# A change to a kernel

A Trainium2 kernel in Tile. Each change is traced through the code before it is run; then its result is given, and at the end why.

## The inputs

From the reference program:

~~~python
kernel_name = 'mk_macaron_d2_jaxref_r8_47e290'
~~~

The reference program's inputs, by name, type and shape:

~~~text
L0_attn_x: float32 [2, 1024, 128]
L0_attn_W_qkv: float32 [384, 128]
L0_attn_b_qkv: float32 [384]
L0_ffn_Win: float32 [128, 64]
L0_ffn_bin_: float32 [64]
L0_ffn_W1: float32 [64, 16]
L0_ffn_b1: float32 [64, 16]
L0_ffn_W2: float32 [64, 16]
L0_ffn_b2: float32 [64]
L0_ffn_Wout: float32 [64, 128]
L0_ffn_bout: float32 [128]
L1_attn_Wi_f: float32 [772, 128]
L1_attn_conv_w_f: float32 [512, 1, 4]
L1_attn_conv_b_f: float32 [512]
L1_attn_dt_bias_f: float32 [4]
L1_attn_A_log_f: float32 [4]
L1_attn_D_f: float32 [4]
L1_attn_norm_w_f: float32 [256]
L1_attn_Wo_f: float32 [128, 256]
L1_attn_Wi_b: float32 [772, 128]
L1_attn_conv_w_b: float32 [512, 1, 4]
L1_attn_conv_b_b: float32 [512]
L1_attn_dt_bias_b: float32 [4]
L1_attn_A_log_b: float32 [4]
L1_attn_D_b: float32 [4]
L1_attn_norm_w_b: float32 [256]
L1_attn_Wo_b: float32 [128, 256]
L1_ffn_gate_w: float32 [8, 128]
L1_ffn_w1: float32 [8, 128, 448]
L1_ffn_w2: float32 [8, 448, 128]
L1_ffn_w3: float32 [8, 128, 448]
~~~

## The kernel

This version passes the check below. Parts that the changes do not touch are left out, as marked.

~~~python
import heapq
import math
from contextlib import ExitStack
from itertools import chain
import numpy as np
import concourse.bass as bass
import concourse.tile as tile
from concourse import mybir
F32 = mybir.dt.float32
F32R = mybir.dt.float32r
I32 = mybir.dt.int32
AF = mybir.ActivationFunctionType
ALU = mybir.AluOpType
AX = mybir.AxisListType
PSUM = bass.MemoryType.PSUM
DRAM = bass.MemoryType.DRAM
B, T, D = 2, 1024, 128
NB = T // 128
E, CAP = 8, 320
NSLOT = E * CAP
FBS = (128, 128, 128, 64)
YB = 107
EPS = 1e-5
SCALE = 1.0 / math.sqrt(8.0)
BOUND = 40.0
S1, S2, S3, S4, S5 = (0.0, 1.0), (0.0, 1.0), (0.0, 1.0), (0.0, 1.5), (0.0, 1.0)
LG = (0, 1, 1)
MP = (0, 0)
BB = dict(A="0", C="1", Q="0", T="2", R="2", Z="3", Y="4", M="567", X="567")
BC = dict(A="0", C="15", Q="6", T="0", R="2", Z="3", Y="47")
BD = dict(A="0", C="1", Q="0", T="2", R="2", Z="3", Y="4", M="567", X="567")
BE = dict(A="01", M="234567", X="234567")
def _bc(ap, shape):
    return ap.broadcast_to(shape)
def _drive(main, *others):
    streams = (main,) + others
    heap = [(t, i) for i, (t, _, _) in enumerate(streams)]
    heapq.heapify(heap)
    while heap:
        t, i = heapq.heappop(heap)
        _, c, g = streams[i]
        for d in g:
            heapq.heappush(heap, (t + c * d, i))
            break
        else:
            if i == 0:
                return
class Net:
    def __init__(self, ctx, tc, I, out, stages=6):
        self.tc, self.nc, self.I, self.out, self.stages = tc, tc.nc, I, out, stages
        ec = ctx.enter_context
        pool = lambda st, name, **k: st.enter_context(tc.tile_pool(name=name, bufs=1, reuse_waits="tile", **k))
        self.cst = ec(tc.tile_pool(name="cst", bufs=1))
        self.sm = ec(tc.tile_pool(name="sm", bufs=2))
        self.dr = ec(tc.tile_pool(name="dr", bufs=1, space=DRAM))
        self.wp = pool(ctx, "wp")
        k4 = pool(ctx, "k4")
        A = ExitStack()
        self.big = pool(A, "att")
        with ExitStack() as S:
            self.ps, self.k4 = pool(S, "psA", space=PSUM), pool(S, "k4A")
            self.phase(13, False, A="012", B="34567")
            self.setup()
            if stages > 1:
                self.attw()
            self.run(self.start(0))
            if stages == 1:
                self.run(self.start(1))
        self.k4 = k4
        if stages > 1:
            self.md = self.big2 = pool(A, "att2")
            with ExitStack() as S:
                self.ps = pool(S, "psB", space=PSUM)
                self.phase(7, True, A="0", B="0")
                self.prep(0, 0)
                self.guard(0)
                self.attn(0, self.start(1))
                self.prep(1, 0)
                self.guard(1)
                self.attn(1, self.early())
        A.close()
        P = ExitStack()
        self.ps = pool(P, "psC", space=PSUM)
        self.phase(7, False, A="0", B="1", M="4567", X="23")
        self.big, self.mw, self.md = pool(ctx, "rest"), pool(ctx, "mw"), pool(ctx, "mdB")
        if stages > 3:
            self.moew()
        self.lnact = True
        pre = self.moe_pre if stages > 3 else None
        if stages < 6:
            if stages > 2:
                self.run(self.ffn0(1, pre))
            self.tail()
            P.close()
            return
        banks = lambda **k: setattr(self, "banks", k)
        g1 = self.ffn0(1, pre)
        _drive((S1[0], S1[1], self.moe(0)), (0, 1, g1))
        self.run(g1)
        banks(**BB)
        self.lgpool = LG[0]
        self.mambaw()
        self.mulpool = MP[0]
        m0, m1 = self.mamba(0, pre), self.mamba(1, pre)
        _drive((S2[0], S2[1], self.moe(1)), (0, 1, m0))
        banks(**BC)
        self.lgpool = LG[1]
        _drive((0, 1, m0), (S3[0], S3[1], m1))
        banks(**BD)
        self.lgpool = LG[2]
        f0, f1 = (chain(self.moe(b), self.gather(b), self.store(b)) for b in range(B))
        _drive((0, 1, m1), (S4[0], S4[1], f0))
        banks(**BE)
        _drive((0, 1, f1), (S5[0], S5[1], f0))
        P.close()
    def tail(self):
        self.banks = BB
        if self.stages > 3:
            self.run(chain(self.moe(0), self.moe(1)))
        if self.stages > 4:
            self.mambaw()
        for b in range(B):
            if self.stages > 4:
                self.run(self.mamba(b))
            elif self.stages > 3:
                self.run(self.gather(b))
            self.run(self.store(b))
    def store(self, b):
        for i in range(NB):
            self.nc.sync.dma_start(self.out[b, i * 128 : (i + 1) * 128, :], self.x[b][:, i, :])
            yield 0.2
    def early(self):
        if self.stages > 2:
            yield from self.ffn0(0, self.moe_pre if self.stages > 3 else None)
    def phase(self, nt4, shadow, **banks):
        self.nt4, self.shadow, self.banks, self.turn = nt4, shadow, banks, {}
        self.lnact = self.mulpool = self.lgpool = False
    @staticmethod
    def run(gen):
        for _ in gen:
            pass
    def start(self, b):
        yield from self.ffn0(b)
        if self.stages > 1:
            yield from self.qkv(b)
    def pt(self, tag, shape, name):
        q = self.banks[tag]
        k = self.turn[q] = self.turn.get(q, -1) + 1
        return self.ps.tile(shape, F32, name=name, tag="p" + q[k % len(q)], bufs=1)
    def pA(self, shape, name):
        return self.pt("A", shape, name)
    def pB(self, shape, name):
        return self.pt("B", shape, name)
    def t4(self, shape, name, dt=F32):
        return self.k4.tile(shape, dt, name=name, tag="t4", bufs=self.nt4)
    def t1(self, shape, name, bufs, dt=F32, tag=None):
        return self.md.tile(shape, dt, name=name, tag=tag or name, bufs=bufs)
    def ts(self, shape, name, dt=F32):
        n = math.prod(shape[1:])
        tag = "ts1" if n == 1 else "ts16" if n <= 16 else "ts"
        return self.sm.tile(shape, dt, name=name, tag=tag, bufs={"ts1": 16, "ts16": 20, "ts": 18}[tag])
    def ctile(self, name, shape, dt=F32):
        return self.cst.tile(shape, dt, name=name, tag=name)
    def cload(self, name, q=None, pool=None):
        ap = self.I[name]
        t = (pool or self.cst).tile(list(ap.shape), F32, name="c_" + name, tag="c_" + name)
        (q or self.nc.sync).dma_start(t, ap)
        return t
    def setup(self):
        nc, I = self.nc, self.I
        self.x, self.rt, self.lnout, self.lnh, self.ms, self.xc, self.cnt, self.sc = [], {}, {}, {}, {}, {}, {}, {}
        for b in range(B):
            t = self.ctile(f"x{b}", [128, NB, D])
            for n in range(2):
                nc.sync.dma_start(
                    t[:, n * 4 : n * 4 + 4, :], I["x"][b, n * 512 : (n + 1) * 512].rearrange("(i p) d -> p i d", p=128)
                )
            self.x.append(t)
        c = self.cload("consts", nc.scalar)
        self.ident = c[:, 0:128]
# ... lines 181 to 191 left out
        fpk = self.wp.tile([128, 4, D], F32, name="fpk", tag="W2")
# ... lines 193 to 201 left out
        self.V = self.wp.tile([128, 8, D], F32, name="V", tag="W4")
# ... lines 203 to 222 left out
        self.Xd = [self.dr.tile([NSLOT, D], F32, name=f"Xd{b}", tag=f"Xd{b}") for b in range(B)]
        self.Yd = [self.dr.tile([NSLOT, D], F32, name=f"Yd{b}", tag=f"Yd{b}") for b in range(B)]
# ... lines 225 to 230 left out
        self.gate = self.cload("gate", nc.scalar)
    def mambaw(self):
        nc, I = self.nc, self.I
        self.wz = self.wp.tile([128, 512], F32, name="wz", tag="W2")
        nc.sync.dma_start(self.wz, I["wz"])
        nc.gpsimd.tensor_scalar(self.wz, self.wz, 0.5, 0.0, ALU.mult, ALU.add)
        self.wx = self.wp.tile([128, 2, 4, 128], F32, name="wx", tag="W4")
# ... lines 238 to 248 left out
        hb = self.mw.tile([128, 2, 8], F32, name="hb", tag="hb")
        nc.sync.dma_start(hb, I["headp"].partition_broadcast(128))
        self.dtb = hb[:, 0, :]
        self.Abc = self.mw.tile([128, 8], F32, name="Abc", tag="Abc")
# ... lines 253 to 255 left out
        self.Dg = self.mw.tile([128, 4, 128], F32, name="Dg", tag="Dg")
        for j in range(4):
            nc.gpsimd.tensor_scalar(self.Dg[:, j, :], self.ident, dc[:, j : j + 1], 0.0, ALU.mult, ALU.add)
        kr = self.mw.tile([128, 256], F32R, name="kr", tag="kr")
        kc = self.t4([128, 256], "kc")
        nc.sync.dma_start(kc, I["kmask"])
        nc.vector.tensor_copy(kr, kc)
        self.Kr = (kr[:, 0:128], kr[:, 128:256])
    def ln(self, b, h):
        nc = self.nc
        x = self.x[b]
        if self.lnh.get(b) is None:
            small = lambda name, w, n: self.sm.tile([128, NB] + w, F32, name=name, tag=name, bufs=n)
            self.lnh[b] = small("st", [6], 2), small("mv", [2], 3), small("ve", [], 3), small("rs", [], 3), small("nm", [], 3)
            self.lnout[b] = self.t4([128, NB, D], "xn"), self.t4([128, T], "xT")
            st, mv, ve, rs, nm = self.lnh[b]
        else:
            st, mv, ve, rs, nm = self.lnh[b]
            self.lnh[b] = None
        xn, xT = self.lnout[b]
        q = slice(h * 4, h * 4 + 4)
        for i in range(h * 4, h * 4 + 4):
            nc.vector.bn_stats(st[:, i, :], x[:, i, :])
            nc.vector.bn_aggr(mv[:, i, :], st[:, i, :])
        nc.vector.tensor_scalar(ve[:, q], mv[:, q, 1], EPS, None, ALU.add)
        nc.gpsimd.tensor_tensor(rs[:, q], ve[:, q], self.nhalf[:, q], ALU.pow)
        nc.vector.scalar_tensor_tensor(nm[:, q], mv[:, q, 0], -1.0, rs[:, q], ALU.mult, ALU.mult)
        for i in range(h * 4, h * 4 + 4):
            if not self.shadow and (i % 2 or self.lnact):
                nc.scalar.activation(xn[:, i, :], x[:, i, :], AF.Identity, bias=nm[:, i : i + 1], scale=rs[:, i : i + 1])
            else:
                nc.vector.tensor_scalar(xn[:, i, :], x[:, i, :], rs[:, i : i + 1], nm[:, i : i + 1], ALU.mult, ALU.add)
        pt = self.pA([128, 512], "pt")
        for i in range(4):
            nc.tensor.transpose(pt[:, i * 128 : (i + 1) * 128], xn[:, h * 4 + i, :], self.ident)
        (nc.scalar.copy if h == 0 and not self.shadow else nc.vector.tensor_copy)(xT[:, h * 512 : (h + 1) * 512], pt)
    def proj(self, w, xT, n, ps=None):
        if ps is None:
            ps = self.pB([128, 512], "proj")
        self.nc.tensor.matmul(ps, w, xT[:, n * 512 : (n + 1) * 512], start=True, stop=True)
        return ps
    def ffn0(self, b, then=None):
        nc = self.nc
        fb = self.fbias[1 if self.shadow else 0]
        for n in range(2):
            self.ln(b, n)
            xs = self.x[b][:, n * 4 : n * 4 + 4, :]
            nc.gpsimd.tensor_tensor(xs, xs, _bc(fb.unsqueeze(1), [128, 4, D]), ALU.add)
            yield 3.0
        xn, xT = self.lnout[b]
        x = self.x[b].rearrange("p i d -> p (i d)")
        for n in range(2):
            ps = self.proj(self.win2, xT, n)
            sg = self.t4([128, 2, 512], "sg")
            s2 = sg[:, 0]
            if self.shadow:
                nc.vector.tensor_scalar(s2, ps, self.bin2, None, ALU.add)
                g = sg[:, 1]
                rr = self.t4([128, 2, 512], "rr")
                for j in range(8):
                    rj = rr[:, j % 2]
                    nc.vector.tensor_scalar(rj, s2, self.w1c[:, j : j + 1], self.nb1[:, j : j + 1], ALU.mult, ALU.max)
                    if j == 0:
                        nc.vector.tensor_scalar(g, rj, self.w2c[:, 0:1], None, ALU.mult)
                    else:
                        nc.vector.scalar_tensor_tensor(g, rj, self.w2c[:, j : j + 1], g, ALU.mult, ALU.add)
                po = self.pB([128, 4, D], "po")
                for i in range(4):
                    nc.tensor.matmul(po[:, i, :], g[:, i * 128 : (i + 1) * 128], self.wo2h, start=True, stop=True)
            else:
                nc.scalar.activation(s2, ps, AF.Identity, bias=self.bin2)
                r = []
                for j in range(8):
                    if j % 2 == 0:
                        rr = self.t4([128, 2, 512], "r")
                    w = self.w1c[:, j : j + 1]
                    rj = rr[:, j % 2]
                    if j in self.jmax:
                        nc.vector.tensor_scalar(rj, s2, w, self.nb1[:, j : j + 1], ALU.mult, ALU.max)
                    else:
                        nc.scalar.activation(rj, s2, AF.Relu, bias=self.b1c[:, j : j + 1], scale=w)
                    r.append(rj)
                po = self.pB([128, 4, D], "po")
                for i in range(4):
                    for j in range(8):
                        nc.tensor.matmul(
                            po[:, i, :], r[j][:, i * 128 : (i + 1) * 128], self.V[:, j, :], start=(j == 0), stop=(j == 7)
                        )
            xs = x[:, n * 512 : (n + 1) * 512]
            nc.vector.tensor_add(xs, xs, po.rearrange("p i d -> p (i d)"))
            yield 8.0
            if then:
                yield from then(b, n)
    def attw(self):
        nc = self.nc
        self.wqkv = self.cload("wqkv", nc.scalar, self.big)
        self.bqk = self.cload("bqk", nc.scalar, self.big)
        self.bv = self.big.tile([128, D], F32, name="bv", tag="bv")
        nc.scalar.dma_start(self.bv, self.I["bv"].partition_broadcast(128))
        self.cs = self.cload("rope", nc.sync, self.big)
        qk = self.big.tile([128, 3, T], F32R, name="qk", tag="qk")
        self.qS, self.kst = [qk[:, 0, :], qk[:, 1, :]], qk[:, 2, :]
        nc.gpsimd.memset(qk[:, 0:2, :].bitcast(F32), 0.0)
        nc.gpsimd.memset(qk[:, 2, :].bitcast(F32), 1.0)
        self.vaug = [self.big.tile([128, NB, 168], F32, name=f"va{b}", tag=f"va{b}") for b in range(B)]
        for va in self.vaug:
            nc.gpsimd.memset(va, 0.0)
            nc.vector.memset(va[:, :, 0:144].rearrange("p k (h c) -> p k h c", c=9)[:, :, :, 8:9], 1.0)
        self.shift = [self.dr.tile([32, T], F32, name=f"shift{b}", tag=f"shift{b}") for b in range(B)]
        row = self.t4([32, T], "row")
        nc.vector.memset(row, 0.0)
        for b in range(B):
            nc.sync.dma_start(self.shift[b], row)
        self.split = [[] for _ in range(B)]
        self.flag()
    def flag(self):
        nc = self.nc
        sq = self.t4([128, 2, 128], "sq")
        wq = self.wqkv[:, 0:4, :].rearrange("p (a c) m -> p a c m", c=2)[:, :, 0, :]
        nc.vector.tensor_mul(sq, wq, wq)
# ... lines 376 to 386 left out
        fl = self.sm.tile([1, 1], I32, name="fl", tag="fl", bufs=1)
        nc.vector.tensor_scalar(fl, bm, (BOUND / (SCALE * (D + 1))) ** 2, None, ALU.is_gt)
        self.rv = nc.values_load(fl[0:1, 0:1], min_val=0, max_val=1)
    def qkv(self, b):
# ... lines 391 to 394 left out
        xn, xT = self.lnout[b]
        for t in range(2):
# ... lines 397 to 406 left out
            hi, lo = (self.big.tile([128, T], F32R, name="hl", tag="hl", bufs=8) for _ in range(2))
# ... lines 408 to 426 left out
    def guard(self, b):
        nc, tc = self.nc, self.tc
        with tc.If(self.rv > 0):
            if True:
                q, k = (self.t4([128, T], "rot") for _ in range(2))
                for r, (hi, lo) in zip((q, k), self.split[b]):
                    nc.vector.tensor_add(r, hi, lo)
                mxq = self.t1([128, 16, NB], "mxq", 1)
                qm = self.t4([128, T], "qm")
                for h in range(16):
                    nc.vector.tensor_scalar(qm, q, self.headm[:, h : h + 1], None, ALU.mult)
                    for i in range(NB):
                        mh = self.ts([128, 2], "mh")
                        for n in range(2):
                            ps = self.proj(qm[:, i * 128 : (i + 1) * 128], k, n)
                            nc.vector.tensor_reduce(mh[:, n : n + 1], ps, AX.X, ALU.max)
                        nc.vector.tensor_max(mxq[:, h, i : i + 1], mh[:, 0:1], mh[:, 1:2])
                pm = self.pA([128, 128], "pm")
                nc.tensor.transpose(pm, mxq.rearrange("p h i -> p (h i)"), self.ident)
                sh = self.t1([128, 128], "sh", 1)
                nc.vector.tensor_scalar(sh, pm, -1.0, None, ALU.mult)
                shh = self.t1([128, 128], "shh", 1, F32R)
                shl = self.t1([128, 128], "shl", 1, F32R)
                nc.vector.tensor_copy(shh, sh)
                nc.vector.tensor_sub(shl, sh, shh.bitcast(F32))
                for h in range(16):
                    for t, s in enumerate((shh, shl)):
                        nc.sync.dma_start(
                            self.shift[b][2 * h + t, :].rearrange("(i q) -> i q", q=128),
                            s.bitcast(F32)[h * NB : (h + 1) * NB, :],
                        )
    def prep(self, b, hg):
        nc = self.nc
        qhl, khl = self.split[b]
        qS, kst = self.qS[hg % 2], self.kst
        src = slice(hg * 32, hg * 32 + 32)
        for t, (iq, ik) in enumerate(((0, 0), (0, 1), (1, 0))):
            dst = slice(t * 32, t * 32 + 32)
            nc.sync.dma_start(kst.bitcast(F32)[dst, :], khl[ik][src, :])
            nc.sync.dma_start(qS.bitcast(F32)[dst, :], qhl[iq][src, :])
        kS = self.big2.tile([128, 4, T], F32R, name="kS", tag="kS", bufs=2)
        for h in range(4):
            nc.gpsimd.tensor_scalar(kS[:, h, :], kst.bitcast(F32), self.hsel[:, h : h + 1], 1.0, ALU.mult, ALU.mult)
        self.ready = qS, kS
    def shifts(self, b, hg):
        self.nc.sync.dma_start(self.ready[0].bitcast(F32)[96:104, :], self.shift[b][hg * 8 : hg * 8 + 8, :])
        return self.ready
    def attn(self, b, side):
        nc, tc = self.nc, self.tc
        va = self.vaug[b]
        S = {0: self.shifts(b, 0)}
        U = [(hg, n, kb) for hg in range(4) for n in range(2) for kb in range(NB)]
        P, av = {}, {}
        def scores(u):
            hg, n, kb = U[u]
            qS, kS = S[hg]
            P[u] = self.big2.tile([128, 4, 512], F32, name="P", tag="P", bufs=2)
            for pr in range(2):
                sc = self.ps.tile([128, 2, 512], F32, name="sc", tag="p2", bufs=3)
# ... lines 486 to 494 left out
        def values(u):
            hg, n, kb = U[u]
            if kb == 0:
                av[hg, n] = self.ps.tile([128, 512], F32, name="av", tag="av", bufs=1)
# ... lines 499 to 513 left out
        def finish(u):
            hg, n, kb = U[u]
            avs = av.pop((hg, n))
            pT = self.ps.tile([128, 2, 512], F32, name="pT", tag="p2", bufs=3)
# ... lines 518 to 520 left out
            rin = self.sm.tile([128, 4, 4, 1], F32, name="rin", tag="rin", bufs=2)
# ... lines 522 to 527 left out
        with tc.manual_schedule(engines={mybir.EngineType.PE, mybir.EngineType.Activation}):
            for u in range(len(U) + 2):
                if u < len(U):
# ... lines 531 to 534 left out
                    scores(u)
                if 0 <= u - 1 < len(U):
                    values(u - 1)
                if u >= 2 and U[u - 2][2] == NB - 1:
                    finish(u - 2)
        with tc.high_priority(offset=tc.cur_priority - p0):
            self.run(side)
    def moew(self):
        nc = self.nc
        self.w13h, self.w13l = [], []
        self.w2 = self.big.tile([128, E, 4, D], F32, name="w2", tag="w2")
        nc.sync.dma_start(self.w2[:, :, 0:3, :], self.I["w2a"])
        for q in range(2):
            nc.sync.dma_start(self.w2[64 * q : 64 * q + 64, q::2, 3, :], self.I["w2b"][:, q::2])
        for e in range(E):
            t = self.big.tile([128, 2, 896], F32R, name="w13", tag=f"w13{e}")
            h, l = t[:, 0], t[:, 1]
            for k, (c0, c1) in enumerate(((0, 256), (256, 512), (512, 704), (704, 896))):
                raw = self.t1([128, c1 - c0], "raw", 6, tag="u")
                nc.sync.dma_start(raw, self.I["w13"][:, e, c0:c1])
                hk, lk = h[:, c0:c1], l[:, c0:c1]
                nc.scalar.activation(hk, raw, AF.Copy, scale=0.5 if k % 2 == 0 else 1.0)
                if k % 2 == 0:
                    nc.vector.scalar_tensor_tensor(lk, raw, 0.5, hk.bitcast(F32), ALU.mult, ALU.subtract)
                else:
                    nc.vector.tensor_sub(lk, raw, hk.bitcast(F32))
            self.w13h.append(h), self.w13l.append(l)
    def route(self, b, h):
        nc = self.nc
        xT = self.lnout[b][1]
        sh3 = [128, 4, E]
        pl = self.pA(sh3, "pl")
        for i in range(4):
            c = h * 4 + i
            nc.tensor.matmul(pl[:, i, :], xT[:, c * 128 : (c + 1) * 128], self.gate, start=True, stop=True)
        st = lambda name, shape=sh3, dt=F32: self.ts(shape, name, dt)
        mx = st("lmx", [128, 4, 1])
        nc.vector.tensor_reduce(mx, pl, AX.X, ALU.max)
        lg = st("lg")
        nc.vector.tensor_tensor(lg, pl, _bc(mx, sh3), ALU.subtract)
        ex = st("ex")
        nc.scalar.activation(ex, lg, AF.Exp)
        sme = st("sme", [128, 4, 1])
        nc.vector.tensor_reduce(sme, ex, AX.X, ALU.add)
        nc.vector.reciprocal(sme, sme)
        p = st("p")
        nc.vector.tensor_tensor(p, ex, _bc(sme, sh3), ALU.mult)
        desc = self.desc.rearrange("p (i e) -> p i e", e=E)
        ohs, ms = [], []
        cur = p
        for k in range(2):
            m = st(f"m{k}", [128, 4, 1])
            nc.vector.tensor_reduce(m, cur, AX.X, ALU.max)
            eq = st(f"eq{k}")
            nc.vector.tensor_tensor(eq, cur, _bc(m, sh3), ALU.is_equal)
            nc.vector.tensor_mul(eq, eq, desc)
            mm = st(f"mm{k}", [128, 4, 1])
            nc.vector.tensor_reduce(mm, eq, AX.X, ALU.max)
            oh = st(f"oh{k}")
            nc.vector.tensor_tensor(oh, eq, _bc(mm, sh3), ALU.is_equal)
            ohs.append(oh), ms.append(m)
            if k == 0:
                cur = st("p2")
                nc.vector.scalar_tensor_tensor(cur, oh, -2.0, p, ALU.mult, ALU.add)
        small = lambda name, w, dt=F32, n=2: self.sm.tile([128] + w, dt, name=name, tag=name, bufs=n)
        if h == 0:
            self.rt[b] = small("ix", [2, NB], I32), small("ixg", [2, NB], I32), small("wk", [2, NB])
            self.cnt[b] = small("cnt", [E, 4])
        ix, ixg, wk = self.rt[b]
        M = st("M", [128, E, 4])
        nc.vector.tensor_add(M.rearrange("p e i -> p i e"), ohs[0], ohs[1])
        Mf = M.rearrange("p e i -> p (e i)")
        inc = self.cnt[b] if h == 0 else st("inc", [128, E, 4])
        nc.vector.tensor_tensor_scan(inc.rearrange("p e i -> p (e i)"), self.scanm, Mf, 0.0, ALU.mult, ALU.add)
        pp = self.pA([128, E * 4], "pp")
        nc.tensor.matmul(pp, self.Um1, Mf, start=True, stop=False)
        if h == 1:
            tot = st("tot", [128, E, 4])
            nc.vector.tensor_tensor(tot, inc, _bc(self.cnt[b][:, :, 3:4], [128, E, 4]), ALU.add)
            inc = tot
        nc.tensor.matmul(pp, self.ones, inc.rearrange("p e i -> p (e i)"), start=False, stop=True)
        big = st("big", [128, E * 4])
        nc.vector.tensor_scalar(big, pp, CAP + 0.5, 1e6, ALU.is_gt, ALU.mult)
        v = st("v", [128, E * 4])
        nc.vector.tensor_add(v, pp, self.soff)
        nc.vector.tensor_add(v, v, big)
        vv = v.rearrange("p (e i) -> p i e", i=4)
        q = slice(h * 4, h * 4 + 4)
        d = st("d", [128, 2, 4])
        for k in range(2):
            t = st(f"t{k}")
            nc.vector.tensor_mul(t, ohs[k], vv)
            nc.vector.tensor_reduce(d[:, k], t, AX.X, ALU.add)
        nc.vector.tensor_copy(ix[:, :, q], d)
        dg = st("dg", [128, 2, 4])
        nc.vector.tensor_scalar(dg, d, float(NSLOT - 1), None, ALU.min)
        nc.vector.tensor_copy(ixg[:, :, q], dg)
        nc.vector.tensor_scalar(d, d, float(NSLOT), 0.5, ALU.is_lt, ALU.mult)
        for k in range(2):
            nc.vector.tensor_mul(wk[:, k, q], d[:, k], ms[k].rearrange("p i o -> p (i o)"))
    def moe_pre(self, b, h):
        nc, tc = self.nc, self.tc
        self.ln(b, h)
        yield 3.0
        self.route(b, h)
        yield 4.0
        xn = self.lnout[b][0]
        ix = self.rt[b][0]
        if h == 0:
            self.sc[b] = []
        for i in range(h * 4, h * 4 + 4):
            for k in range(2):
                ins = nc.gpsimd.indirect_dma_start(
                    out=self.Xd[b],
                    out_offset=bass.IndirectOffsetOnAxis(ap=ix[:, k, i : i + 1], axis=0),
                    in_=xn[:, i, :],
                    in_offset=None,
                    bounds_check=NSLOT - 1,
                    oob_is_err=False,
                )
                for q in self.sc[b]:
                    tc.declare_no_dep(ins.ins, q.ins, reason="the rows of a scatter are disjoint")
                self.sc[b].append(ins)
            yield 2.2
    def moe(self, b):
# ... lines 660 to 662 left out
        def mm(ps, e, c0, n=128):
            w = slice(c0, c0 + n)
            wh, wl, (xh, xl) = self.w13h[e], self.w13l[e], xs[e]
            nc.tensor.matmul(ps, wh[:, w], xh, start=True, stop=False)
            nc.tensor.matmul(ps, wh[:, w], xl, start=False, stop=False)
            nc.tensor.matmul(ps, wl[:, w], xh, start=False, stop=True)
        def gated(p1, p3, tag, bufs, pool):
            th = self.t1([128, CAP], "th", 2)
            nc.scalar.activation(th, p1, AF.Tanh)
            u = self.t1([128, CAP], tag, bufs)
            nc.vector.scalar_tensor_tensor(u, th, 1.0, p3, ALU.add, ALU.mult)
            if pool:
                h1 = self.t1([128, CAP], "h1", 1)
                nc.scalar.copy(h1, p1)
                nc.gpsimd.tensor_mul(u, u, h1)
            else:
                nc.vector.tensor_mul(u, u, p1)
            return u
        def block(e, f):
            p1, p3 = self.pt("M", [128, CAP], "ph1"), self.pt("M", [128, CAP], "ph3")
            mm(p1, e, (0, 128, 512)[f])
            mm(p3, e, (256, 384, 704)[f])
            gs.setdefault(e, []).append(gated(p1, p3, "u", 6, f == 1 and self.mulpool))
        def tail(e):
            p1, p3 = self.pt("M", [128, CAP], "ph1"), self.pt("M", [128, CAP], "ph3")
            for p, c0 in ((p1, 640), (p3, 832)):
                mm(p, e + 1, c0 - 64)
                mm(p[0:64, :], e, c0, 64)
            gs[e, "t"] = gated(p1, p3, "ut", 2, False)
# ... lines 692 to 716 left out
        yield 4.0
    def gather(self, b, blocks=range(NB)):
        nc = self.nc
        Yd = self.Yd[b]
        ix, ixg, wk = self.rt[b]
        for i in blocks:
            for k in range(2):
                yg = self.t1([128, D], "yg", 3)
                nc.gpsimd.indirect_dma_start(
                    out=yg,
                    out_offset=None,
                    in_=Yd,
                    in_offset=bass.IndirectOffsetOnAxis(ap=ixg[:, k, i : i + 1], axis=0),
                    bounds_check=NSLOT - 1,
                    oob_is_err=False,
                )
                xi = self.x[b][:, i, :]
                nc.vector.scalar_tensor_tensor(xi, yg, wk[:, k, i : i + 1], xi, ALU.mult, ALU.add)
            yield 2.2
# ... lines 736 to 751 left out
    def yout(self, b, e, gs):
        nc = self.nc
        Yd = self.Yd[b]
        py = self.pt("X", [YB, 3, D], "py")
        for j in range(3):
            s0 = min(j * YB, CAP - YB)
            sl = slice(s0, s0 + YB)
            for f in range(3):
                nc.tensor.matmul(py[:, j, :], gs[e][f][:, sl], self.w2[:, e, f, :], start=(f == 0), stop=False)
            r0 = 64 * (e % 2)
            nc.tensor.matmul(
                py[:, j, :],
                gs[e - e % 2, "t"][r0 : r0 + 64, sl],
                self.w2[r0 : r0 + 64, e, 3, :],
                start=False,
                stop=True,
                tile_position=(r0, 0),
            )
        y = self.t1([YB, 3, D], "y", 2)
        nc.scalar.copy(y, py)
        r0 = e * CAP
        nc.sync.dma_start(Yd[r0 : r0 + 2 * YB, :].rearrange("(j p) d -> p j d", p=YB), y[:, 0:2, :])
        nc.sync.dma_start(Yd[r0 + 2 * YB : r0 + CAP, :], y[3 * YB - CAP :, 2, :])
    def conv(self, d, qt, xT):
        nc = self.nc
        W = T // 4
        cc = self.t4([128, 4, W], "cc")
        t0 = qt * W
        edge = qt == (0 if d == 0 else 3)
        w0, wn = (t0, W) if edge else (t0 - 3 if d == 0 else t0, W + 3)
        o0 = t0 - w0
        for j in range(4):
            ps = self.pt("C", [128, wn], "pcv")
            nc.tensor.matmul(ps, self.wx[:, d, j, :], xT[:, w0 : w0 + wn], start=True, stop=True)
            c = cc[:, j, :]
            cw = self.convw[:, d, j]
            nc.scalar.activation(c, ps[:, o0 : o0 + W], AF.Identity, bias=self.convb[:, d, j], scale=cw[:, 3:4])
            for k in range(3):
                s = 3 - k
                if not edge:
                    o, i_ = c, ps[:, 3 - s : 3 - s + W] if d == 0 else ps[:, s : s + W]
                elif d == 0:
                    o, i_ = c[:, s:], ps[:, : W - s]
                else:
                    o, i_ = c[:, : W - s], ps[:, s:W]
                nc.vector.scalar_tensor_tensor(o, i_, cw[:, k : k + 1], o, ALU.mult, ALU.add)
            if j % 2:
                th = self.t1([128, 2, W], "cth", 1)
                c = cc[:, j - 1 : j + 1, :]
                nc.scalar.activation(th, c, AF.Tanh)
                nc.vector.scalar_tensor_tensor(c, th, 1.0, c, ALU.add, ALU.mult)
        return cc
    def steps(self, b, n):
        nc, sm = self.nc, self.sm
        xT = self.lnout[b][1]
        sh = [128, NB, 8]
        mt = lambda name, shape, dt=F32: sm.tile(shape, dt, name=name, tag=name, bufs=2)
        if self.ms.get(b) is None:
            self.ms[b] = mt("dt", sh), mt("dAs", [128, NB, 2, 8]), mt("ee", [128, 3, 2, NB, 4])
        dt, dAs, ee = self.ms[b]
        if True:
            hh = [128, 4, 8]
            dA, dAr = self.ts(hh, "dA"), self.ts(hh, "dAr", F32R)
            k = slice(n * 4, n * 4 + 4)
            pd = self.pA(hh, "pd")
            for i in range(4):
                c = n * 4 + i
                nc.tensor.matmul(pd[:, i, :], xT[:, c * 128 : (c + 1) * 128], self.wdt, start=True, stop=True)
            v = self.ts(hh, "dv")
            nc.vector.tensor_tensor(v, pd, _bc(self.dtb.unsqueeze(1), hh), ALU.add)
            a = self.ts(hh, "da")
            nc.vector.scalar_tensor_tensor(a, v, -1.0, v, ALU.mult, ALU.max)
            e = self.ts(hh, "de")
            nc.scalar.activation(e, a, AF.Exp, scale=-1.0)
            z = self.ts(hh, "dz")
            nc.vector.tensor_scalar(z, e, 2.0, None, ALU.add)
            nc.vector.reciprocal(z, z)
            nc.vector.tensor_mul(z, z, e)
            w = self.ts(hh, "dw")
            nc.vector.tensor_mul(w, z, z)
            q = self.ts(hh, "dq")
            nc.vector.tensor_scalar(q, w, 2.0 / 15.0, None, ALU.mult)
            for m in (13, 11, 9, 7, 5, 3):
                nc.vector.scalar_tensor_tensor(q, q, 2.0 / m, w, ALU.add, ALU.mult)
            nc.vector.scalar_tensor_tensor(q, q, 2.0, z, ALU.add, ALU.mult)
            nc.vector.scalar_tensor_tensor(dt[:, k], v, 0.0, q, ALU.max, ALU.add)
            nc.vector.tensor_tensor(dA, dt[:, k], _bc(self.Abc.unsqueeze(1), hh), ALU.mult)
            nc.vector.tensor_copy(dAr, dA)
            nc.gpsimd.tensor_copy(dAs[:, k, 0, :], dAr.bitcast(F32))
            nc.vector.tensor_sub(dAs[:, k, 1, :], dA, dAr.bitcast(F32))
            pc = self.pA([128, 3, 2, 4, 4], "pc")
            for d in range(2):
                r = dA[:, :, 4 * d : 4 * d + 4]
                nc.tensor.matmul(pc[:, 0, d], self.Ule if d == 0 else self.Lge, r, start=True, stop=True)
                nc.tensor.matmul(pc[:, 1, d], self.Kr[d].bitcast(F32), r, start=True, stop=True)
                nc.tensor.matmul(pc[:, 2, d], self.ones, r, start=True, stop=True)
            for j in range(3):
                nc.scalar.activation(ee[:, j, :, k, :], pc[:, j], AF.Exp)
            for d in range(2):
                nc.vector.tensor_mul(ee[:, 1, d, k], ee[:, 1, d, k], dt[:, k, 4 * d : 4 * d + 4])
    def mamba_head(self, b, h):
        yield from self.gather(b, range(h * 4 + 3, h * 4 - 1, -1))
        self.ln(b, h)
        yield 3.0
        self.steps(b, h)
        yield 3.0
    def mamba(self, b, then=None):
        nc = self.nc
        self.ms[b] = None
        yield from self.mamba_head(b, 1)
        xT = self.lnout[b][1]
        dt, dAs, ee = self.ms[b]
        xc = [{}, {}]
        s4 = [128, 4, 64]
        H = [None, None]
        A, Bs = {}, {}
        def ch(i, d):
            return i if d == 0 else NB - 1 - i
        def part_a(i, d):
            ci = ch(i, d)
            x0, x1, Bc, Cc = (xc[d][ci // 2][:, j, (ci % 2) * 128 : (ci % 2 + 1) * 128] for j in range(4))
            pt = self.pt("Q", [128, 512], "ptm")
            for j, s in enumerate((x0, x1, Bc)):
                nc.tensor.transpose(pt[:, j * 128 : (j + 1) * 128], s, self.ident)
            nc.tensor.matmul(pt[:, 384:512], Bc, Cc, start=True, stop=True)
            xb = self.t1([128, 384], "xb", 3)
            nc.scalar.copy(xb, pt[:, 0:384])
            msk = self.Ule if d == 0 else self.Lge
            Gm = self.t1([128, 1, 128], "Gm", 2)
            nc.vector.tensor_mul(Gm[:, 0, :], pt[:, 384:512], msk)
            rds, four = [], [128, 4, 128]
            for q in range(2):
                rd = self.t1(four, "rd", 3, F32R)
                a = dAs[:, ci, q, 4 * d : 4 * d + 4]
                nc.gpsimd.tensor_tensor(rd, _bc(msk.unsqueeze(1), four), _bc(a.unsqueeze(2), four), ALU.mult)
                rds.append(rd)
            pD = self.pt("R", [128, 512], "pD")
            for q in range(2):
                nc.tensor.matmul(pD, self.Kr[d], rds[q].rearrange("p h t -> p (h t)"), start=(q == 0), stop=(q == 1))
            L = self.t1([128, 4, 128], "L", 3)
# ... lines 892 to 901 left out
        def part_b(i, d):
            ci = ch(i, d)
            L, xb, xdt, xde, x0, x1, Cc = A.pop((i, d))
            fl = lambda t: t.rearrange("p h c -> p (h c)")
            bch = lambda ap: _bc(ap.unsqueeze(2), s4)
            pz = self.pt("Z", [128, 2, 256], "pzh")
            nc.tensor.matmul(pz[:, 0], xT[:, ci * 128 : (ci + 1) * 128], self.wz[:, d * 256 : (d + 1) * 256], start=True, stop=True)
            zs = self.t1([128, 256], "zs", 2)
            nc.scalar.activation(zs, pz[:, 0], AF.Tanh)
            nc.vector.scalar_tensor_tensor(zs, zs, 1.0, pz[:, 0], ALU.add, ALU.mult)
            py = self.pt("Y", [128, 2, 4, 64], "pym")
            for j, xj in enumerate((x0, x1)):
                nc.tensor.matmul(py[:, 0, 2 * j : 2 * j + 2, :], xj, self.Dg[:, 2 * d + j, :], start=(j == 0), stop=False)
            for h in range(4):
                nc.tensor.matmul(py[:, 0, h, :], L[:, h, :], xdt[:, h, :], start=False, stop=(h == 3))
            y = self.t1(s4, "ym", 3)
            if i > 0:
                nc.tensor.matmul(fl(py[:, 1]), Cc, fl(H[d]), start=True, stop=True)
                nc.vector.tensor_tensor(y, py[:, 1], bch(ee[:, 0, d, ci]), ALU.mult)
                nc.vector.tensor_add(y, y, py[:, 0])
            else:
                nc.scalar.copy(y, py[:, 0])
            if i < NB - 1:
                nc.tensor.matmul(pz[:, 1], xb[:, 256:384], fl(xde), start=True, stop=True)
                Hn = self.t1(s4, f"H{b}", 2)
                if i == 0:
                    nc.vector.tensor_copy(fl(Hn), pz[:, 1])
                else:
                    nc.gpsimd.tensor_tensor(Hn, H[d], bch(ee[:, 2, d, ci]), ALU.mult)
                    nc.vector.tensor_add(fl(Hn), fl(Hn), pz[:, 1])
                H[d] = Hn
            yf = fl(y)
            nc.vector.tensor_mul(yf, yf, zs)
            ss = self.ts([128, 1], "ss")
            nc.scalar.activation(fl(py[:, 0]), yf, AF.Square, accum_out=ss)
            rs = self.ts([128, 1], "rsm")
            nc.vector.tensor_scalar(ss, ss, 4.0 / 256.0, 4.0 * EPS, ALU.mult, ALU.add)
            nc.gpsimd.tensor_tensor(rs, ss, self.nhalf[:, 0:1], ALU.pow)
            Bs[i, d] = yf, rs
        def part_c(i, d):
            ci = ch(i, d)
            yf, rs = Bs.pop((i, d))
            pT = self.pt("T", [128, 3, 128], "pTm")
            for j in range(2):
                nc.tensor.transpose(pT[:, j, :], yf[:, j * 128 : (j + 1) * 128], self.ident)
            yT = self.t1([128, 2, 128], "yT", 2)
            nc.scalar.copy(yT, pT[:, 0:2, :])
            for j in range(2):
                nc.tensor.matmul(pT[:, 2, :], yT[:, j, :], self.wo[:, d, j, :], start=(j == 0), stop=(j == 1))
            xi = self.x[b][:, ci, :]
            nc.vector.scalar_tensor_tensor(xi, pT[:, 2, :], rs, xi, ALU.mult, ALU.add)
        S = [(i, d) for d in (1, 0) for i in range(NB)]
        def cv(k):
            i, d = S[k]
            q = ch(i, d) // 2
            xc[d][q] = self.conv(d, q, xT)
        cv(0)
        yield 5.0
        for k in range(len(S) + 2):
            if 0 <= k - 2:
                part_c(*S[k - 2])
                yield 1.0
                i, d = S[k - 2]
                if d == 0 and i % 4 == 3 and then:
                    yield from then(b, i // 4)
            if 0 <= k - 1 < len(S):
                part_b(*S[k - 1])
                yield 2.0
            if k < len(S):
                part_a(*S[k])
                yield 2.0
            if k == 1:
                yield from self.mamba_head(b, 0)
            if k % 2 == 1 and k + 1 < len(S):
                cv(k + 1)
                yield 5.0
# ... lines 978 to 995 left out
def _rope():
    f = np.float32
    freqs = (f(1.0) / np.power(f(10000.0), np.arange(0, 8, 2, dtype=f) / f(8))).astype(f)
    ang = (np.arange(T, dtype=f)[:, None] * freqs[None, :]).astype(f)
    cos, sin = np.cos(ang).astype(f), np.sin(ang).astype(f)
    ch = np.arange(128)
    i = (ch % 8) // 2
    c = cos[:, i].T
    s = sin[:, i].T * np.where(ch % 2 == 0, f(-1), f(1))[:, None]
    return np.stack([c, s], 1).astype(f)
def _arrays(inp):
    g = {k: np.asarray(v) for k, v in inp.items()}
    A = {}
# ... lines 1009 to 1028 left out
    W, bb = g["L0_attn_W_qkv"], g["L0_attn_b_qkv"]
# ... lines 1030 to 1056 left out
def build(nc, arrays, stages=6):
    I = {
        k: nc.dram_tensor(f"in_{k}_dram", v.shape, mybir.dt.from_np(v.dtype), kind="ExternalInput").ap()
        for k, v in arrays.items()
    }
    out = nc.dram_tensor("out_0_dram", (B, T, D), F32, kind="ExternalOutput").ap()
    with tile.TileContext(nc, schedule_with_timeline_sim=True) as tc, ExitStack() as ctx:
        Net(ctx, tc, I, out, stages)
def kernel(**inputs):
    import concourse.bacc as bacc
    from concourse.bass_utils import run_bass_kernel_spmd
    A = _arrays(inputs)
    nc = bacc.Bacc("TRN2", target_bir_lowering=False, num_devices=1)
    build(nc, A)
    r = run_bass_kernel_spmd(nc, [{f"in_{k}_dram": v for k, v in A.items()}], core_ids=[0])
    return r.results[0]["out_0_dram"]
~~~

## The check

Each version is built for the chip and then run in the instruction-level simulator with its race detector on. The run must end, and the outputs must be finite and agree with the reference within bounds. A version can fail by a data race, a semaphore race, a deadlock, NaN or inf, wrong values, a read of memory that it has not written, or a refusal by the build. The simulator fills memory that was never written with NaN and refuses most reads of bytes that still belong to an earlier tile. Tile gives a tile its slot at its first write; tiles of one tag take their slots in the order in which the code first writes them, while other ready work may be reordered; a deadlock over slots is found when the kernel is built.

## Change 1, to the kernel above

~~~diff
--- before.py
+++ after.py
@@ -26,6 +26,8 @@
 S1, S2, S3, S4, S5 = (0.0, 1.0), (0.0, 1.0), (0.0, 1.0), (0.0, 1.5), (0.0, 1.0)
 LG = (0, 1, 1)
 MP = (0, 0)
+Y = (3.0, 3.0, 3.0)
+SLOTS = dict(t="01234", xn1="5", xnp="6", xT0="4", xT1="5", xn0="6", cc0="01", cc1="23")
 BB = dict(A="0", C="1", Q="0", T="2", R="2", Z="3", Y="4", M="567", X="567")
 BC = dict(A="0", C="15", Q="6", T="0", R="2", Z="3", Y="47")
 BD = dict(A="0", C="1", Q="0", T="2", R="2", Z="3", Y="4", M="567", X="567")
@@ -59,7 +61,7 @@
         self.big = pool(A, "att")
         with ExitStack() as S:
             self.ps, self.k4 = pool(S, "psA", space=PSUM), pool(S, "k4A")
-            self.phase(13, False, A="012", B="34567")
+            self.phase(dict(t="0123456789abc"), False, A="012", B="34567")
             self.setup()
             if stages > 1:
                 self.attw()
@@ -71,7 +73,7 @@
             self.md = self.big2 = pool(A, "att2")
             with ExitStack() as S:
                 self.ps = pool(S, "psB", space=PSUM)
-                self.phase(7, True, A="0", B="0")
+                self.phase(dict(t="0123456"), True, A="0", B="0")
                 self.prep(0, 0)
                 self.guard(0)
                 self.attn(0, self.start(1))
@@ -81,7 +83,7 @@
         A.close()
         P = ExitStack()
         self.ps = pool(P, "psC", space=PSUM)
-        self.phase(7, False, A="0", B="1", M="4567", X="23")
+        self.phase(SLOTS, False, A="0", B="1", M="4567", X="23")
         self.big, self.mw, self.md = pool(ctx, "rest"), pool(ctx, "mw"), pool(ctx, "mdB")
         if stages > 3:
             self.moew()
@@ -132,8 +134,8 @@
     def early(self):
         if self.stages > 2:
             yield from self.ffn0(0, self.moe_pre if self.stages > 3 else None)
-    def phase(self, nt4, shadow, **banks):
-        self.nt4, self.shadow, self.banks, self.turn = nt4, shadow, banks, {}
+    def phase(self, slots, shadow, **banks):
+        self.slots, self.shadow, self.banks, self.turn = slots, shadow, banks, {}
         self.lnact = self.mulpool = self.lgpool = False
     @staticmethod
     def run(gen):
@@ -151,14 +153,16 @@
         return self.pt("A", shape, name)
     def pB(self, shape, name):
         return self.pt("B", shape, name)
-    def t4(self, shape, name, dt=F32):
-        return self.k4.tile(shape, dt, name=name, tag="t4", bufs=self.nt4)
+    def t4(self, shape, name, role="t"):
+        q = self.slots.get(role, self.slots["t"])
+        k = self.turn["s" + q] = self.turn.get("s" + q, -1) + 1
+        return self.k4.tile(shape, F32, name=name, tag="s" + q[k % len(q)], bufs=1)
     def t1(self, shape, name, bufs, dt=F32, tag=None):
         return self.md.tile(shape, dt, name=name, tag=tag or name, bufs=bufs)
-    def ts(self, shape, name, dt=F32):
+    def ts(self, shape, name, b=0, dt=F32):
         n = math.prod(shape[1:])
-        tag = "ts1" if n == 1 else "ts16" if n <= 16 else "ts"
-        return self.sm.tile(shape, dt, name=name, tag=tag, bufs={"ts1": 16, "ts16": 20, "ts": 18}[tag])
+        tag, bufs = ("ts1", 8) if n == 1 else ("ts16", 10) if n <= 16 else ("ts", 14)
+        return self.sm.tile(shape, dt, name=name, tag=f"{tag}{b}", bufs=bufs)
     def ctile(self, name, shape, dt=F32):
         return self.cst.tile(shape, dt, name=name, tag=name)
     def cload(self, name, q=None, pool=None):
@@ -261,13 +265,14 @@
         nc.sync.dma_start(kc, I["kmask"])
         nc.vector.tensor_copy(kr, kc)
         self.Kr = (kr[:, 0:128], kr[:, 128:256])
-    def ln(self, b, h):
+    def ln(self, b, h, kind="t", half=False):
         nc = self.nc
         x = self.x[b]
         if self.lnh.get(b) is None:
             small = lambda name, w, n: self.sm.tile([128, NB] + w, F32, name=name, tag=name, bufs=n)
             self.lnh[b] = small("st", [6], 2), small("mv", [2], 3), small("ve", [], 3), small("rs", [], 3), small("nm", [], 3)
-            self.lnout[b] = self.t4([128, NB, D], "xn"), self.t4([128, T], "xT")
+            xT = None if half else self.t4([128, T], "xT", "xT" + kind)
+            self.lnout[b] = self.t4([128, NB, D], "xn", "xn" + kind), xT
             st, mv, ve, rs, nm = self.lnh[b]
         else:
             st, mv, ve, rs, nm = self.lnh[b]
@@ -288,7 +293,11 @@
         pt = self.pA([128, 512], "pt")
         for i in range(4):
             nc.tensor.transpose(pt[:, i * 128 : (i + 1) * 128], xn[:, h * 4 + i, :], self.ident)
-        (nc.scalar.copy if h == 0 and not self.shadow else nc.vector.tensor_copy)(xT[:, h * 512 : (h + 1) * 512], pt)
+        if half:
+            xT = self.lnout[b, h] = self.sm.tile([128, 512], F32, name="xTh", tag="xTh", bufs=1)
+        else:
+            xT = xT[:, h * 512 : (h + 1) * 512]
+        (nc.scalar.copy if h == 0 and not self.shadow else nc.vector.tensor_copy)(xT, pt)
     def proj(self, w, xT, n, ps=None):
         if ps is None:
             ps = self.pB([128, 512], "proj")
@@ -561,13 +570,12 @@
             self.w13h.append(h), self.w13l.append(l)
     def route(self, b, h):
         nc = self.nc
-        xT = self.lnout[b][1]
+        xT = self.lnout[b, h]
         sh3 = [128, 4, E]
         pl = self.pA(sh3, "pl")
         for i in range(4):
-            c = h * 4 + i
-            nc.tensor.matmul(pl[:, i, :], xT[:, c * 128 : (c + 1) * 128], self.gate, start=True, stop=True)
-        st = lambda name, shape=sh3, dt=F32: self.ts(shape, name, dt)
+            nc.tensor.matmul(pl[:, i, :], xT[:, i * 128 : (i + 1) * 128], self.gate, start=True, stop=True)
+        st = lambda name, shape=sh3, dt=F32: self.ts(shape, name, b, dt)
         mx = st("lmx", [128, 4, 1])
         nc.vector.tensor_reduce(mx, pl, AX.X, ALU.max)
         lg = st("lg")
@@ -634,7 +642,7 @@
             nc.vector.tensor_mul(wk[:, k, q], d[:, k], ms[k].rearrange("p i o -> p (i o)"))
     def moe_pre(self, b, h):
         nc, tc = self.nc, self.tc
-        self.ln(b, h)
+        self.ln(b, h, "p", True)
         yield 3.0
         self.route(b, h)
         yield 4.0
@@ -772,10 +780,10 @@
         r0 = e * CAP
         nc.sync.dma_start(Yd[r0 : r0 + 2 * YB, :].rearrange("(j p) d -> p j d", p=YB), y[:, 0:2, :])
         nc.sync.dma_start(Yd[r0 + 2 * YB : r0 + CAP, :], y[3 * YB - CAP :, 2, :])
-    def conv(self, d, qt, xT):
+    def conv(self, b, d, qt, xT):
         nc = self.nc
         W = T // 4
-        cc = self.t4([128, 4, W], "cc")
+        cc = self.t4([128, 4, W], "cc", f"cc{b}")
         t0 = qt * W
         edge = qt == (0 if d == 0 else 3)
         w0, wn = (t0, W) if edge else (t0 - 3 if d == 0 else t0, W + 3)
@@ -811,25 +819,25 @@
         dt, dAs, ee = self.ms[b]
         if True:
             hh = [128, 4, 8]
-            dA, dAr = self.ts(hh, "dA"), self.ts(hh, "dAr", F32R)
+            dA, dAr = self.ts(hh, "dA", b), self.ts(hh, "dAr", b, F32R)
             k = slice(n * 4, n * 4 + 4)
             pd = self.pA(hh, "pd")
             for i in range(4):
                 c = n * 4 + i
                 nc.tensor.matmul(pd[:, i, :], xT[:, c * 128 : (c + 1) * 128], self.wdt, start=True, stop=True)
-            v = self.ts(hh, "dv")
+            v = self.ts(hh, "dv", b)
             nc.vector.tensor_tensor(v, pd, _bc(self.dtb.unsqueeze(1), hh), ALU.add)
-            a = self.ts(hh, "da")
+            a = self.ts(hh, "da", b)
             nc.vector.scalar_tensor_tensor(a, v, -1.0, v, ALU.mult, ALU.max)
-            e = self.ts(hh, "de")
+            e = self.ts(hh, "de", b)
             nc.scalar.activation(e, a, AF.Exp, scale=-1.0)
-            z = self.ts(hh, "dz")
+            z = self.ts(hh, "dz", b)
             nc.vector.tensor_scalar(z, e, 2.0, None, ALU.add)
             nc.vector.reciprocal(z, z)
             nc.vector.tensor_mul(z, z, e)
-            w = self.ts(hh, "dw")
+            w = self.ts(hh, "dw", b)
             nc.vector.tensor_mul(w, z, z)
-            q = self.ts(hh, "dq")
+            q = self.ts(hh, "dq", b)
             nc.vector.tensor_scalar(q, w, 2.0 / 15.0, None, ALU.mult)
             for m in (13, 11, 9, 7, 5, 3):
                 nc.vector.scalar_tensor_tensor(q, q, 2.0 / m, w, ALU.add, ALU.mult)
@@ -851,10 +859,11 @@
                 nc.vector.tensor_mul(ee[:, 1, d, k], ee[:, 1, d, k], dt[:, k, 4 * d : 4 * d + 4])
     def mamba_head(self, b, h):
         yield from self.gather(b, range(h * 4 + 3, h * 4 - 1, -1))
-        self.ln(b, h)
-        yield 3.0
+        yield Y[0]
+        self.ln(b, h, str(b))
+        yield Y[1]
         self.steps(b, h)
-        yield 3.0
+        yield Y[2]
     def mamba(self, b, then=None):
         nc = self.nc
         self.ms[b] = None
@@ -932,9 +941,9 @@
                 H[d] = Hn
             yf = fl(y)
             nc.vector.tensor_mul(yf, yf, zs)
-            ss = self.ts([128, 1], "ss")
+            ss = self.ts([128, 1], "ss", b)
             nc.scalar.activation(fl(py[:, 0]), yf, AF.Square, accum_out=ss)
-            rs = self.ts([128, 1], "rsm")
+            rs = self.ts([128, 1], "rsm", b)
             nc.vector.tensor_scalar(ss, ss, 4.0 / 256.0, 4.0 * EPS, ALU.mult, ALU.add)
             nc.gpsimd.tensor_tensor(rs, ss, self.nhalf[:, 0:1], ALU.pow)
             Bs[i, d] = yf, rs
@@ -954,7 +963,7 @@
         def cv(k):
             i, d = S[k]
             q = ch(i, d) // 2
-            xc[d][q] = self.conv(d, q, xT)
+            xc[d][q] = self.conv(b, d, q, xT)
         cv(0)
         yield 5.0
         for k in range(len(S) + 2):
~~~

### Trace

1. The diff, hunk by hunk.
 - Adds constants `Y` and `SLOTS`. Every `SLOTS` string indexes one-buffer tags `s0`..`s6`.
 - The three `phase` calls pass a dict in place of 13, 7 and 7. The last is `phase(SLOTS, False, A="0", B="1", ...)`, and `phase` still empties `turn`.
 - `t4` drops the tag `t4` with `bufs=self.nt4`. It picks `"s" + q[k % len(q)]` with `bufs=1`, counting per string.
 - `ts` gains `b`: tags `ts10`, `ts160`, `ts0` and their `b=1` forms, with 8, 10 and 14 buffers.
 - `ln` gains `kind` and `half`. With `half` the transposed half goes to `xTh` (`[128, 512]`, one buffer in `sm`).
 - `route` reads `self.lnout[b, h]` with local columns, and `moe_pre` calls `ln(b, h, "p", True)`.
 - `conv` and `steps` take or pass `b`. `mamba_head` calls `ln(b, h, str(b))` and yields once more.

2. Half-mode names. `ln(b, h, "p", True)` stores `self.lnout[b] = (xn, None)`, then sets `self.lnout[b, h]` to the `xTh` tile before the copy writes it. `route(b, h)` reads `xT[:, i * 128 : (i + 1) * 128]` for i = 0..3, columns 0..511, all written by the one `[128, 512]` copy. `moe_pre` takes `self.lnout[b][0]`, which is xn. The keys `b` and `(b, h)` do not collide. `xTh` has one buffer; its accessors are the copy and four matmuls into `pl`, none of which needs the next `xTh`. Closed.

3. Can `ffn0` lose its own xT to `moe_pre`? `ffn0` reads `xn, xT = self.lnout[b]` before `then` runs, so its Python locals survive. The name question closes there; the slot question stays open.

4. Shadow phase, `t="0123456"`, for `early()`: xT, xn, sg, rr, then the moe_pre xn, then sg, rr. That is seven consecutive allocations on seven tags, so none falls on the live xT. The 13-slot phase makes 12 allocations for one non-shadow `ffn0` (xT, xn, and twice sg plus four r), so n = 1 ends short of wrapping onto xT. The t4 calls of `qkv` and part of `setup` and `flag` are left out; nothing is claimed about them.

5. Last phase, `g1 = self.ffn0(1, pre)`. Default `kind="t"` gives roles `xTt` and `xnt`. Neither is in `SLOTS`, so both fall back to `"01234"`. Call xT's position s, so xn is at s+1 if no other stream allocates between; `moe` is partly left out and may move the counter between yields. Does that matter? After the second `yield 3.0`, the n = 0 body runs to `yield 8.0` with no yield. `shadow` is False, so it allocates `sg` and then `rr` at j = 0, 2, 4, 6: five consecutive allocations from a five-entry string. They cover `s0`..`s4` whatever the counter holds, so one of them must carry xT's tag.

6. With no intervening allocation: xT `s0`, xn `s1`, sg `s2`, r(0) `s3`, r(2) `s4`, r(4) `s0`, r(6) `s1`. Can r(4) wait harmlessly? xn on `s1` dies after its transposes, so r(6) is fine. xT on `s0` is still read by `ps = self.proj(self.win2, xT, n)` at n = 1. So r(4)'s first write waits for that matmul.

7. Is that matmul free to run first? It writes a `pB` tile, and here `B="1"`, tag `p1`, `bufs=1`. The code order of first writes on `p1` is proj(n=0), po(n=0), proj(n=1). po(n=0) is filled by `nc.tensor.matmul(po[:, i, :], r[j][...], self.V[:, j, :], ...)` for j = 0..7, hence by r(4), and is then read by `nc.vector.tensor_add(xs, xs, po...)`. The cycle is: r(4) waits for xT's release, which waits for proj(n=1), which waits for po(n=0)'s release, which waits for r(4). If the wrap lands on sg or another r, po needs that tile equally, so the cycle stands for every counter value. The old tag with seven buffers let xn's freed slot be taken and left xT alone.

8. The Mamba roles. For b = 0, xn is on `s6`, xT on `s4` and cc on `s0`/`s1`: separate. For b = 1, `xn1="5"` and `xT1="5"`, so both tiles share the single buffer of `s5`. Are they alive together? `mamba_head(1, 1)` first writes xn, transposes blocks 4..7 into pt, then copies pt into `xT[:, 512:1024]`, which is xT's first write and needs xn released. `mamba_head(1, 0)` reuses the same xn, since `self.lnh[b]` is not None, so the release needs its transposes too. Those write a new pt on `A="0"`, tag `p0`, one buffer. That waits for the earlier pt's release, and the copy that reads the earlier pt is the one waiting for `s5`. This is a second cycle, with no left-out line in it.

9. The remaining hunks. `steps` for one half holds dA, dAr, dv, da, de, dz, dw and dq, eight `ts` tiles of 32 elements, within 14. Part_b's ss and rs use `ts1{b}` with eight buffers and live about one trip. The `cc` strings `"01"` and `"23"` alternate, and x0, x1, Bc and Cc are views of a cc whose last reader is part_b two chunks on, so two per stream is tight. Whether overlap with the `t` string adds further waits need not be decided. The extra `yield Y[0]` changes emission order. No operand changes engine or memory kind: `xTh` is SBUF, written by ScalarE or VectorE and read by TensorE.

10. Weighing. Steps 7 and 8 each give a cycle of slot waits that no reordering escapes, because each edge is a data dependence, a one-buffer release or the order of first writes within a tag. The cycle in `ffn0(1)` is met first, and the one on `s5` stands behind it. A slot cycle is found at build time, before any value, race or NaN could show. The forecast is that the build stops on a deadlock.

Verdict before the run: it deadlocks (chance of passing: 3 in 100).

### Result

The version deadlocked.

~~~text
DeadlockException: Deadlock detected!
Tile wz_6308 (needed by I-6309, InstDMACopy from kernel.py::239) is waiting for a slot of tag 'W2' of pool 'wp' (bufs=1); all of that tag's slots are held by fpk_88.
Tile wx_6311 (needed by I-6312, InstDMACopy from kernel.py::242) is waiting for a slot of tag 'W4' of pool 'wp' (bufs=1); all of that tag's slots are held by V_96.
Tile r_5440 (needed by I-5441, InstTensorScalarPtr from kernel.py::343) is waiting for a slot of tag 's0' of pool 'k4' (bufs=1); all of that tag's slots are held by xT_5347.
Tile proj_5877 (needed by I-5878, InstMatmult from kernel.py::304) is waiting for a slot of tag 'p1' of pool 'psC' (bufs=1); all of that tag's slots are held by po_5446.
If the tiles on a line above must be live at the same time, raise bufs= for their tag or give some of them another tag.
  line 1079, in kernel: build(nc, A)
  line 1072, in build: with tile.TileContext(nc, schedule_with_timeline_sim=True) as tc, ExitStack() as ctx:
~~~

## Trying a fix

Steps 5 to 7 found it: r_5440 needs s0, held by xT_5347, while proj_5877 needs p1, held by po_5446. Roles xTt and xnt leave the rotating string; W2 and W4 are waits behind it. Step 8's xn1 moves to s3, free until the second cc1.

~~~diff
--- before.py
+++ after.py
@@ -28,5 +28,5 @@
 MP = (0, 0)
 Y = (3.0, 3.0, 3.0)
-SLOTS = dict(t="01234", xn1="5", xnp="6", xT0="4", xT1="5", xn0="6", cc0="01", cc1="23")
+SLOTS = dict(t="01234", xTt="5", xnt="6", xn1="3", xnp="6", xT0="4", xT1="5", xn0="6", cc0="01", cc1="23")
 BB = dict(A="0", C="1", Q="0", T="2", R="2", Z="3", Y="4", M="567", X="567")
 BC = dict(A="0", C="15", Q="6", T="0", R="2", Z="3", Y="47")
~~~

Each ffn0 half now puts sg and four r tiles on s0 to s4 while xT stays on s5. In mamba(1), cv(0) takes s2 and mamba_head(1, 0) finishes with xn on s3 before cv(2) needs it. The slot count is unchanged. Any t4 calls in the left-out lines of moe, overlapping moe_pre streams on xTh and s6, and the larger sm pool remain risks, but likely mild ones. Chance of passing: 77 in 100.

The patched version passed the check.

The pass confirms that one changed line lets the build finish and the outputs agree; the patched version was not run on a chip. It cures the fault for the check and keeps the seven tags. "Each ffn0 half" holds only for the last phase, since the other phases' dicts have no such roles. W2 and W4 as "waits behind it", and the word on `moe`, rest partly on left-out lines. `xn1="3"` was not run alone. It gives up some freedom: the second cc of `mamba(1)` waits for xn.

## Why change 1 failed

Tile gives a tile its slot at its first write, and the message shows that a tile waits while its tag's only slot is held. A rotation over one-buffer tags fixes which tile must leave, even one that still has a reader. In this phase the old tag `t4` had seven buffers, so a new tile could take any freed slot and pass over the live xT. The wait becomes a deadlock only because it closes on itself: xT_5347 is released after the n = 1 `proj`, that tile waits on `p1` for po_5446, and po_5446 is filled from r_5440.

On a chip. The build stops while the instructions are being ordered, so no program exists and nothing reaches a chip.

On a chip. The build stops while the instructions are being ordered, so no program exists and nothing reaches a chip.

The trace in hindsight. Steps 5 to 7 decided it, with an argument that holds for any counter value, so the partly unseen `moe` did not matter. The recount agrees: five draws from a five-entry string, 12 allocations against 13 slots in the first phase, seven draws on seven tags in `early()`, eight `ts` tiles in `steps`.

Step 8 named a second cycle, `xn1="5"` with `xT1="5"` through the single `p0`. The code supports it, but the message does not list it, and no run tested it alone: the patched version, with `xn1="3"`, changed both places at once.

Step 4 rightly left the `t4` calls of `qkv`, `setup` and `flag` open.

To carry over. When a pool tag with several buffers is split into one-buffer tags taken in rotation, count the draws made while the longest-lived tile still has a reader, look up every role with its default, and follow the wrapped tile's wait through the one-buffer PSUM tags.
